# A change to a kernel

A Trainium2 kernel in raw Bass. Each change is traced through the code before it is run; then its result is given, and at the end why.

## The kernel

This version passes the check below. Parts that the changes do not touch are left out, as marked.

~~~python
from contextlib import ExitStack
import concourse.bass as bass
from concourse import mybir
ALU = mybir.AluOpType
ACT = mybir.ActivationFunctionType
F32 = mybir.dt.float32
F32R = mybir.dt.float32r
P = 128
D = 1024
ND = D // P
TOKENS = 2048
T = 512
CHUNKS = TOKENS // T
NS = 16
RANK = 32
HID = 2752
NH = -(-HID // P)
LORA = 16
LORA_AT = HID % P
EPS = 1e-5
PAIRS = ND // 2
GROUPS = NS * PAIRS
LOG1P = [0.9999999403953552, -0.4999949336051941, 0.3331909477710724, -0.24842961132526398,
         0.19105929136276245, -0.13663087785243988, 0.07822412997484207, -0.029504142701625824,
         0.005232425406575203]
MOD_ORDER = [1, 0, 2, 3, 4, 5]
CA, SA, GA, SB, CB, GB = range(6)
MOD_SLOTS = 16
PARTS = [(0, 7), (7, 14), (14, NH)]
PART_MAX = 8
UNITS = [("lora_a", 0, 0)]
for part, (k0, k1) in enumerate(PARTS):
# ... lines 33 to 35 left out
NU = len(UNITS)
GU_COLS = (ND + 1) * P
LA_COLS = 2 * 2 * LORA
TD_COLS = LORA_AT + LORA
SLOT = GU_COLS
RAW_SLOTS, HI_SLOTS = 2, 3
AHEAD_SPLIT, AHEAD_LOAD = 2, 4
assert NU % RAW_SLOTS == 0 and NU % HI_SLOTS == 0 and NU % 2 == 0
def unit_at(*unit):
    return UNITS.index(unit)
def unit_cols(u):
    kind, part, _ = UNITS[u % NU]
    n = PARTS[part][1] - PARTS[part][0]
    return {"lora_a": ND * LA_COLS, "gate": GU_COLS, "up": GU_COLS, "lora_down": n * TD_COLS, "down": n * P}[kind]
POLY = 3
PIECES = [((None, 0), 20)]
def norm_pieces(n):
    at = [(n * PAIRS + q) for q in range(PAIRS)]
    return ([((None, 0), 6 * n), (("sums", n), 0.1), ((None, 0), 8)] + [(("center", k), 1.3) for k in at] + [((None, 0), 6), (("squares", n), 0.1)]
            + [((None, 0), 8), (("rstd", n), 4)] + [(("norm", k), 1.3) for k in at])
# ... lines 56 to 62 left out
for g in range(GROUPS):
    PIECES += [(("states", g), 1.3), (("group", g), 2.5)]
PIECES += norm_pieces(1) + [(("h2", q), 0.5) for q in range(PAIRS)]
SCAN_SHARE = 0.985
def unit_passes(u):
    kind, part, _ = UNITS[u]
    n = PARTS[part][1] - PARTS[part][0]
# ... lines 70 to 78 left out
            at[u].append(piece)
        done += w
    return at
PIECES_ALONE = [piece for piece, _ in PIECES if piece[0] is not None]
SCAN_AT = scan_at()
def build(nc, x_c, mod_w, cT, ident, x_proj, dt_proj, dt_bias, a_log, d_vec, w_la, w_gu, w_td, w_dn, out_c):
    acc_dram = nc.dram_tensor("acc_scratch", (CHUNKS, P, ND, T), F32, kind="Internal").ap()
    with ExitStack() as ctx:
        def sb(name, shape, dt=F32, to=ctx):
            return to.enter_context(nc.sbuf_tensor(name, shape, dt))
        def sem(name):
            return ctx.enter_context(nc.semaphore(name))
        y = sb("y", [P, ND, T])
        hb = sb("hb", [P, ND, T])
        dtb = sb("dtb", [P, ND, T])
        ring = sb("ring", [P, 3, 2, T])
        xs = sb("xs", [P, T], F32R)
        xdt = sb("xdt", [RANK, T])
        hst = sb("hst", [P, NS * ND])
        sel = sb("sel", [P, 64], F32R)
        xpw = sb("xpw", [P, ND, P])
        dtw = sb("dtw", [RANK, D])
# ... lines 101 to 106 left out
        epsc = sb("epsc", [P, 1])
        identf = sb("identf", [P, 64])
        raw = sb("raw", [P, RAW_SLOTS, SLOT])
        whi = sb("whi", [P, HI_SLOTS, SLOT], F32R)
        wlo = sb("wlo", [P, HI_SLOTS, SLOT], F32R)
        ts = sb("ts", [LA_COLS, T], F32R)
        tda = sb("tda", [P, T])
        hid = sb("hid", [P, 2, T])
        pin = sb("pin", [P, 2, T])
        pout = sb("pout", [P, 2, T])
        with ExitStack() as early:
            modw = sb("modw", [P, MOD_SLOTS, ND, P], to=early)
        xhi = sb("xhi", [P, ND, T], F32R)
        xlo = sb("xlo", [P, ND, T], F32R)
        hhi = sb("hhi", [P, PART_MAX, T], F32R)
        hlo = sb("hlo", [P, PART_MAX, T], F32R)
        FP = ctx.enter_context(nc.psum_tensor("FP", [P, 2, T], F32))
        DA = ctx.enter_context(nc.psum_tensor("DA", [P, 2, T], F32))
        BB = ctx.enter_context(nc.psum_tensor("BB", [P, 2, T], F32))
        CC = ctx.enter_context(nc.psum_tensor("CC", [P, 2, T], F32))
        d_const, d_x, d_x2 = sem("const_loaded"), sem("x_loaded"), sem("x2_stored")
        d_modw = [sem(f"modw_loaded{s}") for s in range(MOD_SLOTS)]
        d_raw = [sem(f"raw_loaded{s}") for s in range(RAW_SLOTS)]
        d_pin = [sem(f"part_in_loaded{s}") for s in range(2)]
        d_pout = [sem(f"part_out_stored{s}") for s in range(2)]
        pe_sums, pe_xp, pe_dt, pe_bc = sem("sums_ready"), sem("xproj_ready"), sem("dt_raw_ready"), sem("bc_ready")
        pe_unit, pe_mod = sem("unit_done"), sem("mod_ready")
        a_step, a_sq, a_seed, a_h = sem("scalar_step"), sem("squares_ready"), sem("rsqrt_seed_ready"), sem("h_ready")
        a_h2, a_xs, a_sp = sem("h2_hi_ready"), sem("xs_rounded"), sem("softplus_parts_ready")
        a_da = [sem(f"decay{a}_ready") for a in range(2)]
        a_hi, a_th, a_hh, a_ls = sem("weight_hi_ready"), sem("tanh_ready"), sem("hidden_hi_ready"), sem("lora_rounded")
        a_const = sem("scalar_const_ready")
        v_const, v_step, v_mod = sem("vector_const_ready"), sem("vector_step"), sem("mod_vectors_ready")
        v_center, v_norm, v_xs, v_yinit = sem("centered"), sem("normed"), sem("xs_split"), sem("y_started")
        v_dt, v_dbx, v_hc, v_save = sem("dt_u_ready"), sem("dbx_ready"), sem("state_c_ready"), sem("state_kept")
        v_scan = [sem(f"scan{a}_done") for a in range(2)]
        v_used, v_c, v_hlo = sem("unit_used"), sem("silu_c_half"), sem("lora_lo_ready")
        g_lo, g_add, g_hlo, g_h2 = sem("weight_lo_ready"), sem("y_added"), sem("hidden_lo_ready"), sem("h2_lo_ready")
        N_CONST = 7 * 16
        N_HID = NH + 1
        tmp = [ring[:, 0, 0, :], ring[:, 0, 1, :], ring[:, 1, 0, :], ring[:, 1, 1, :]]
        def pair(t, q):
            return t[:, 2 * q:2 * q + 2, :]
        def over_pair(bank):
            return bank.unsqueeze(1).to_broadcast([P, 2, T])
        def used_by(c, n):
            return c * NU + n + 1
        def done_by(c, n):
            return c * NU + n + 1
        def split_by(c, n):
            return c * NH + n + 1
        def stored_by(c, n):
            return (c * 12 + n + 1) * 16
        def modc(which, i):
            return mod[:, which, i:i + 1]
        def down_seq(part, m):
            return m % 2, part * (ND // 2) + m // 2
        block = ctx.enter_context(nc.Block())
        @block.sync
        def _(sp):
            def load_raw(c, u):
                kind, part, j = UNITS[u % NU]
                k0, k1 = PARTS[part]
                src = {"lora_a": lambda: w_la, "gate": lambda: w_gu[j, 0], "up": lambda: w_gu[j, 1],
                       "lora_down": lambda: w_td[:, k0:k1, :], "down": lambda: w_dn[j, :, k0:k1, :]}[kind]()
                dst = raw[:, u % RAW_SLOTS, 0:unit_cols(u)]
                if len(src.shape) == 3:
                    dst = dst.rearrange("p (k m) -> p k m", k=k1 - k0)
                if c is not None:
                    sp.wait_ge(a_hi, c * NU + u - 1)
                    sp.wait_ge(g_lo, c * NU + u - 1)
                sp.dma_start(dst, src).then_inc(d_raw[u % RAW_SLOTS], 16)
            def store_x2(c):
                sp.wait_ge(g_add, (c + 1) * GROUPS)
                sp.dma_start(acc_dram[c], y[:, :, :]).then_inc(d_x2, 16)
            def load_x(c):
                sp.wait_ge(d_x2, c * 16)
                sp.wait_ge(v_center, 16 * c)
                sp.dma_start(y[:, :, :], x_c[c]).then_inc(d_x, 16)
            def load_part(c, part, m):
                s, k = down_seq(part, m)
                if m >= 2:
                    sp.wait_ge(v_used, used_by(c, unit_at("down", part, m - 2) + 1))
                elif part:
                    sp.wait_ge(v_used, used_by(c, unit_at("down", part - 1, m + ND - 2) + 1))
                else:
                    sp.wait_ge(v_used, used_by(c, 0))
                if part == 0:
                    sp.wait_ge(d_x2, (c + 1) * 16)
                else:
                    sp.wait_ge(d_pout[s], stored_by(c, k - 3))
                sp.dma_start(pin[:, s, :], acc_dram[c, :, m, :]).then_inc(d_pin[s], 16)
            def store_part(c, part, m):
                s, _ = down_seq(part, m)
                to = out_c if part == 2 else acc_dram
                sp.wait_ge(v_used, used_by(c, unit_at("down", part, m) + 1))
                sp.dma_start(to[c, :, m, :], pout[:, s, :]).then_inc(d_pout[s], 16)
            def units(c, scan):
                for u in range(NU):
                    if scan or u + AHEAD_LOAD < NU:
                        load_raw(c, u + AHEAD_LOAD)
                    kind, part, m = UNITS[u]
                    if kind == "down":
                        load_part(c, part, m)
                    if u >= 2 and UNITS[u - 2][0] == "down":
                        store_part(c, *UNITS[u - 2][1:])
                    if scan and ("sums", 1) in SCAN_AT[u]:
                        store_x2(c + 1)
                for u in (NU - 2, NU - 1):
                    store_part(c, *UNITS[u][1:])
            for s in range(2):
                sp.sem_inc(d_pout[s], 16)
            sp.dma_start(vec[:, 2, :], cT).then_inc(d_const, 16)
            sp.dma_start(y[:, :, :], x_c[0]).then_inc(d_x, 16)
# ... lines 221 to 226 left out
            for n in range(6 * ND):
                if n >= MOD_SLOTS:
                    sp.wait_ge(pe_mod, n - MOD_SLOTS + 1)
                sp.dma_start(modw[:, n % MOD_SLOTS, :, :], mod_w[n]).then_inc(d_modw[n % MOD_SLOTS], 16)
                if n == MOD_SLOTS:
                    for u in range(RAW_SLOTS):
                        load_raw(None, u)
            for u in range(RAW_SLOTS, AHEAD_LOAD):
                load_raw(0, u)
            store_x2(0)
            with sp.Fori(0, CHUNKS - 1) as c:
                load_x(c + 1)
                units(c, True)
            units(CHUNKS - 1, False)
            sp.wait_ge(d_x2, CHUNKS * 16)
            for s in range(2):
                sp.wait_ge(d_pout[s], stored_by(CHUNKS, 0))
        @block.tensor
        def _(pe):
            def sums(c, k, of, bank):
                for i in range(ND):
                    last = nc.tensor.matmul(bank, ones[:, :], of[:, i, :], start=(i == 0), stop=(i == ND - 1))
                last.then_inc(pe_sums, 1)
            def scan_piece(c, kind, n):
                if kind == "sums":
                    if n == 0:
                        pe.wait_ge(d_x, (c + 1) * 16)
                    else:
                        pe.wait_ge(g_add, (c + 1) * GROUPS)
                        pe.wait_ge(v_hc, (c + 1) * GROUPS)
                    sums(c, n, y, BB[:, 0, :])
                elif kind == "squares":
                    pe.wait_ge(a_sq, 8 * c + 4 * n + 4)
                    sums(c, n, dtb, BB[:, 1, :])
                elif kind == "project":
                    pe.wait_ge(a_h, PAIRS * (c + 1))
                    for i in range(ND):
                        last = nc.tensor.matmul(CC[:, 0, :], xpw[:, i, :], hb[:, i, :], start=(i == 0), stop=(i == ND - 1))
                    last.then_inc(pe_xp, 1)
                elif kind == "dt":
                    pe.wait_ge(a_xs, c + 1)
                    pe.wait_ge(a_sp, c * PAIRS + n)
                    for a in range(2):
                        i = 2 * n + a
                        last = nc.tensor.matmul(DA[:, a, :], dtw[:, i * P:(i + 1) * P], xdt[:, :], start=True, stop=True)
                    last.then_inc(pe_dt, 1)
                elif (kind, n) == ("states", 0) or kind == "group" and n % PAIRS == 1 and n + PAIRS < GROUPS:
                    s = 0 if kind == "states" else n // PAIRS + 1
                    if s == 0:
                        pe.wait_ge(v_xs, c + 1)
                    elif s >= 2:
                        pe.wait_ge(v_hc, c * GROUPS + PAIRS * (s - 1))
                    for bank, row in ((BB, RANK + s), (CC, RANK + NS + s)):
                        last = nc.tensor.matmul(bank[:, s % 2, :], sel[:, row:row + 1].to_broadcast([P, P]), xs[:, :],
                                                start=True, stop=True)
                    last.then_inc(pe_bc, 1)
            def products(out, pairs, start=True, stop=True):
                n = len(pairs)
                for k, ((w_hi, w_lo), (x_hi, x_lo)) in enumerate(pairs):
                    for e, (w, x) in enumerate(((w_hi, x_hi), (w_hi, x_lo), (w_lo, x_hi))):
                        last = nc.tensor.matmul(out, w, x, start=(start and k == 0 and e == 0),
                                                stop=(stop and k == n - 1 and e == 2))
                return last
            def unit(c, u):
                kind, part, j = UNITS[u]
                s, bank = u % HI_SLOTS, FP[:, u % 2, :]
                hi, lo = whi[:, s, :], wlo[:, s, :]
                k0, k1 = PARTS[part]
                pe.wait_ge(g_lo, c * NU + u + 1)
                pe.wait_ge(v_used, used_by(c, max(0, u - 1)))
                if kind == "lora_a":
                    pe.wait_ge(a_h2, PAIRS * (c + 1))
                    pe.wait_ge(g_h2, PAIRS * (c + 1))
                    last = products(FP[0:LA_COLS, u % 2, :], [
                        ((hi[:, k * LA_COLS:(k + 1) * LA_COLS], lo[:, k * LA_COLS:(k + 1) * LA_COLS]),
                         (xhi[:, k, :], xlo[:, k, :])) for k in range(ND)])
                elif kind in ("gate", "up"):
# ... lines 304 to 312 left out
                else:
                    w = TD_COLS if kind == "lora_down" else P
                    if kind == "lora_down":
                        pe.wait_ge(g_hlo, split_by(c, k1 - (part == 2)))
                    pairs = [((hi[:, k * w:(k + 1) * w], lo[:, k * w:(k + 1) * w]), (hhi[:, (k0 + k) % PART_MAX, :], hlo[:, (k0 + k) % PART_MAX, :]))
                             for k in range(k1 - k0)]
                    out = FP[0:w, u % 2, :]
                    products(out, pairs[:-1], stop=False)
                    if part == 2 and kind == "lora_down":
                        pe.wait_ge(g_hlo, split_by(c, k1))
# ... lines 323 to 338 left out
            for kind, n in PIECES_ALONE:
                if (kind, n) == ("project", 0):
                    mods(0, 3 * ND)
                if (kind, n) == ("group", 2 * PAIRS):
                    mods(3 * ND, 6 * ND)
                scan_piece(0, kind, n)
            pe.wait_ge(v_mod, 2)
# ... lines 346 to 352 left out
        @block.scalar
        def _(act):
            PER = 2 * 2 + PAIRS + 1
            def scan_piece(c, kind, n):
                if kind == "center":
                    q = n % PAIRS
                    act.wait_ge(v_center, 16 * c + 2 * n + 2)
                    nc.scalar.activation(pair(dtb, q), pair(hb, q), ACT.Square).then_inc(a_sq, 1)
                elif kind == "rstd":
                    at = c * PER + (2 + PAIRS) * n
                    act.wait_ge(pe_sums, 4 * c + 2 * n + 2)
                    nc.scalar.activation(tmp[0], BB[:, 1, :], ACT.Ln, scale=1.0 / D, bias=epsc[:, :]).then_inc(a_step, 1)
                    act.wait_ge(a_step, at + 1)
                    nc.scalar.activation(tmp[1], tmp[0], ACT.Exp, scale=-0.5).then_inc(a_step, 1)
                    act.wait_ge(a_step, at + 2)
# ... lines 368 to 390 left out
                elif kind == "project":
                    act.wait_ge(pe_xp, c + 1)
                    if not (isinstance(c, int) and c == 0):
                        act.wait_ge(pe_bc, c * NS)
                        act.wait_ge(pe_dt, c * PAIRS)
                    nc.scalar.activation(xs[:, :], CC[:, 0, :], ACT.Copy)
                    nc.scalar.activation(xdt[:, :], CC[0:RANK, 0, :], ACT.Copy).then_inc(a_xs, 1)
                elif kind == "dt":
                    act.wait_ge(pe_dt, c * PAIRS + n + 1)
                    if n >= 2:
# ... lines 401 to 408 left out
                elif kind == "states":
                    s, q = divmod(n, PAIRS)
                    if s == 0:
                        act.wait_ge(v_dt, c * PAIRS + q + 1)
                    for a in range(2):
                        i = 2 * q + a
                        act.wait_ge(v_scan[a], c * GROUPS + n)
                        nc.scalar.activation(DA[:, a, :], dtb[:, i, :], ACT.Exp,
# ... lines 417 to 420 left out
                if not first:
                    act.wait_ge(pe_unit, done_by(c, max(0, u - HI_SLOTS + 1)))
                nc.scalar.activation(whi[:, s, 0:w], raw[:, r, 0:w], ACT.Copy).then_inc(a_hi, 1)
            def before(c, u):
                kind, part, j = UNITS[u - 1]
                bank = (u - 1) % 2
                if kind == "lora_a":
                    act.wait_ge(pe_unit, done_by(c, u))
                    nc.scalar.activation(ts[:, :], FP[0:LA_COLS, bank, :], ACT.Copy).then_inc(a_ls, 1)
# ... lines 430 to 446 left out
            nc.scalar.activation(sel[:, :], identf[:, :], ACT.Copy).then_inc(a_const, 1)
            for kind, n in PIECES_ALONE:
                scan_piece(0, kind, n)
                if (kind, n) == ("group", 3 * PAIRS):
                    for u in range(AHEAD_SPLIT):
                        split_hi(0, u, first=True)
            with act.Fori(0, CHUNKS - 1) as c:
# ... lines 454 to 469 left out
        def _(dve):
            PER = 2 * 3 + PAIRS * (len(LOG1P) + 1)
            V = nc.vector
            def dbx(c, g):
                s, q = divmod(g, PAIRS)
                if q == 0:
                    dve.wait_ge(pe_bc, c * NS + s + 1)
                if g >= 3:
                    dve.wait_ge(g_add, c * GROUPS + g - 2)
                V.tensor_tensor(ring[:, g % 3, :, :], pair(hb, q), over_pair(BB[:, s % 2, :]), ALU.mult).then_inc(v_dbx, 1)
            def scan_piece(c, kind, n):
                if kind == "center":
                    ln, q = divmod(n, PAIRS)
                    if q == 0:
                        dve.wait_ge(pe_sums, 4 * c + 2 * ln + 1)
                        if ln == 0 and not (isinstance(c, int) and c == 0):
                            dve.wait_ge(g_h2, PAIRS * c)
                    V.scalar_tensor_tensor(out=pair(hb, q), in0=over_pair(BB[:, 0, :]), scalar=-1.0 / D,
                                           in1=pair(y, q), op0=ALU.mult, op1=ALU.add).then_inc(v_center, 2)
                elif kind == "rstd":
                    at = c * PER + (3 + PAIRS * (len(LOG1P) + 1)) * n
                    dve.wait_ge(a_seed, 2 * c + n + 1)
                    V.tensor_scalar(tmp[3], BB[:, 1, :], 1.0 / D, EPS, ALU.mult, ALU.add).then_inc(v_step, 1)
                    dve.wait_ge(v_step, at + 1)
                    V.scalar_tensor_tensor(out=tmp[3], in0=tmp[3], scalar=-0.5, in1=tmp[2], op0=ALU.mult, op1=ALU.mult).then_inc(v_step, 1)
                    dve.wait_ge(v_step, at + 2)
# ... lines 496 to 506 left out
                    last.then_inc(v_yinit, 1)
                elif kind == "split":
                    dve.wait_ge(a_xs, c + 1)
                    V.tensor_tensor(xs[64:128, :], CC[64:128, 0, :], xs[64:128, :].bitcast(F32), ALU.subtract).then_inc(v_xs, 1)
                elif kind == "poly":
                    n, k0 = divmod(n, POLY)
                    at = c * PER + 3 + n * (len(LOG1P) + 1)
# ... lines 514 to 546 left out
                elif kind == "group":
# ... lines 548 to 551 left out
                    for a in range(2):
                        dve.wait_ge(v_scan[a], c * GROUPS + n + 1)
                    V.tensor_copy(hst[:, s * ND + 2 * q:s * ND + 2 * q + 2], buf[:, :, T - 1]).then_inc(v_save, 1)
                    dve.wait_ge(v_save, c * GROUPS + n + 1)
                    V.tensor_tensor(buf, buf, over_pair(CC[:, s % 2, :]), ALU.mult).then_inc(v_hc, 1)
            def used(c, u):
                kind, part, j = UNITS[u - 1]
                bank = (u - 1) % 2
                h = hid[:, j % 2, :]
                if kind == "lora_a":
                    dve.wait_ge(a_ls, c + 1)
# ... lines 563 to 580 left out
                else:
# ... lines 582 to 584 left out
                        V.tensor_tensor(hlo[at, k, :], hid[at, NH % 2, :], hhi[at, k, :].bitcast(F32), ALU.subtract).then_inc(v_hlo, 1)
                    s, k = down_seq(part, j)
                    dve.wait_ge(pe_unit, done_by(c, u))
                    dve.wait_ge(d_pin[s], (c * 12 + k + 1) * 16)
                    dve.wait_ge(d_pout[s], stored_by(c, k))
                    V.scalar_tensor_tensor(out=pout[:, s, :], in0=FP[:, bank, :], scalar=modc(GB, j), in1=pin[:, s, :],
                                           op0=ALU.mult, op1=ALU.add).then_inc(v_used, 1)
# ... lines 592 to 644 left out
        def _(pool):
            G = nc.gpsimd
            def scan_piece(c, kind, n):
                if kind == "group":
                    q = n % PAIRS
                    pool.wait_ge(v_hc, c * GROUPS + n + 1)
                    if n >= PAIRS:
                        pool.wait_ge(g_add, c * GROUPS + n - PAIRS + 1)
                    G.tensor_tensor(pair(y, q), pair(y, q), ring[:, n % 3, :, :], ALU.add).then_inc(g_add, 1)
                elif kind == "h2":
                    pool.wait_ge(a_h2, PAIRS * c + n + 1)
                    G.tensor_tensor(pair(xlo, n), pair(hb, n), pair(xhi, n).bitcast(F32), ALU.subtract).then_inc(g_h2, 1)
            def split_lo(c, u):
                s, r, w = u % HI_SLOTS, u % RAW_SLOTS, unit_cols(u)
                pool.wait_ge(a_hi, c * NU + u + 1)
                G.tensor_tensor(wlo[:, s, 0:w], raw[:, r, 0:w], whi[:, s, 0:w].bitcast(F32), ALU.subtract).then_inc(g_lo, 1)
            def after(c, u):
# ... lines 662 to 666 left out
            pool.sem_inc(g_hlo, 1)
            for kind, n in PIECES_ALONE:
                scan_piece(0, kind, n)
                if (kind, n) == ("group", 3 * PAIRS):
                    for u in range(AHEAD_SPLIT):
                        split_lo(0, u)
            with pool.Fori(0, CHUNKS - 1) as c:
# ... lines 674 to 684 left out
LAST_UP = max(u for u, unit in enumerate(UNITS) if unit[0] == "up")
def layout(L0_attn_x, L0_attn_A_log, L0_attn_D, L0_attn_x_proj_w, L0_attn_dt_proj_w, L0_attn_dt_proj_b,
# ... lines 687 to 689 left out
    def columns(v):
        return v.reshape(ND, P).T
# ... lines 692 to 696 left out
    wm = L0_wmod.reshape(ND, P, 6, ND, P)[:, :, MOD_ORDER].transpose(2, 3, 1, 0, 4).reshape(6 * ND, P, ND, P)
# ... lines 698 to 708 left out
    down = np.zeros((D, NH * P), f)
# ... lines 710 to 713 left out
    down_a[LORA_AT:, :HID] = L0_ffn_down_a
    w_td = down_a.reshape(TD_COLS, NH, P).transpose(2, 1, 0)
    return {
        "x_c": L0_attn_x[0].reshape(CHUNKS, T, ND, P).transpose(0, 3, 2, 1), "mod_w": wm, "cT": columns(L0_c[0]), "ident": np.concatenate([np.eye(64, dtype=f)] * 2),
        "x_proj": xp, "dt_proj": L0_attn_dt_proj_w.T, "dt_bias": columns(L0_attn_dt_proj_b),
        "a_log": L0_attn_A_log.reshape(ND, P, NS).transpose(1, 0, 2).reshape(P, ND * NS), "d_vec": columns(L0_attn_D),
        "w_la": w_la, "w_gu": w_gu.reshape(NH, 2, P, GU_COLS), "w_td": w_td, "w_dn": w_dn,
    }
def kernel(**inputs):
# ... lines 723 to 727 left out
    args = {n: nc.dram_tensor(n, a.shape, F32, kind="ExternalInput").ap() for n, a in arrays.items()}
    out_c = nc.dram_tensor("out_c", (CHUNKS, P, ND, T), F32, kind="ExternalOutput").ap()
# ... lines 730 to 733 left out
~~~

## The check

Each version is built for the chip and then run in the instruction-level simulator with its race detector on. The run must end, and the outputs must be finite and agree with the reference within bounds. A version can fail by a data race, a semaphore race, a deadlock, NaN or inf, wrong values, a read of memory that it has not written, or a refusal by the build. The simulator fills memory that was never written with NaN and refuses most reads of bytes that still belong to an earlier tile. The race detector takes semaphore waits and drains, with what follows from them, as order. Queue order serves between TensorE's matmuls and transposes, except in the row-tile case below; on another engine it does not order a compute instruction's write after an earlier compute instruction's read, whatever the distance. It also counts as data races, when nothing orders them, two engines on one PSUM bank and 32-partition quadrant, reads included; two matmuls from different row tiles of one tiling mode into one bank and quadrant; and two Pool instructions in which different Q7 cores both read or both write the same 16 partitions, the cores being counted from each operand's start partition. A wait on an engine's compute instruction covers its earlier compute instructions. Most reads of SBUF or PSUM bytes last written under another tensor's name are refused, padding included.

## Change 1, to the kernel above

~~~diff
--- before.py
+++ after.py
@@ -20,6 +20,7 @@
 EPS = 1e-5
 PAIRS = ND // 2
 GROUPS = NS * PAIRS
+POOL_GROUPS = list(range(3, GROUPS - 4, 4))
 LOG1P = [0.9999999403953552, -0.4999949336051941, 0.3331909477710724, -0.24842961132526398,
          0.19105929136276245, -0.13663087785243988, 0.07822412997484207, -0.029504142701625824,
          0.005232425406575203]
@@ -40,7 +41,11 @@
 SLOT = GU_COLS
 RAW_SLOTS, HI_SLOTS = 2, 3
 AHEAD_SPLIT, AHEAD_LOAD = 2, 4
-assert NU % RAW_SLOTS == 0 and NU % HI_SLOTS == 0 and NU % 2 == 0
+BANKS = 4
+STAGES = 3
+PER_STAGE = len(PARTS) * ND // STAGES
+assert PER_STAGE * STAGES == len(PARTS) * ND
+assert NU % RAW_SLOTS == 0 and NU % HI_SLOTS == 0 and NU % BANKS == 0
 def unit_at(*unit):
     return UNITS.index(unit)
 def unit_cols(u):
@@ -48,7 +53,7 @@
     n = PARTS[part][1] - PARTS[part][0]
     return {"lora_a": ND * LA_COLS, "gate": GU_COLS, "up": GU_COLS, "lora_down": n * TD_COLS, "down": n * P}[kind]
 POLY = 3
-PIECES = [((None, 0), 20)]
+PIECES = []
 def norm_pieces(n):
     at = [(n * PAIRS + q) for q in range(PAIRS)]
     return ([((None, 0), 6 * n), (("sums", n), 0.1), ((None, 0), 8)] + [(("center", k), 1.3) for k in at] + [((None, 0), 6), (("squares", n), 0.1)]
@@ -63,7 +68,7 @@
 for g in range(GROUPS):
     PIECES += [(("states", g), 1.3), (("group", g), 2.5)]
 PIECES += norm_pieces(1) + [(("h2", q), 0.5) for q in range(PAIRS)]
-SCAN_SHARE = 0.985
+SCAN_SHARE = 0.95
 def unit_passes(u):
     kind, part, _ = UNITS[u]
     n = PARTS[part][1] - PARTS[part][0]
@@ -79,9 +84,21 @@
             at[u].append(piece)
         done += w
     return at
+SCAN_AT = scan_at()
+FIRST_GROUP_UNIT = next(u for u, pieces in enumerate(SCAN_AT) if ("group", 0) in pieces)
+CACHED = list(range(FIRST_GROUP_UNIT + 2, FIRST_GROUP_UNIT + 2 + 2 * 22, 2))
+NC = len(CACHED)
+PREP_AT = {}
+for i in range(NC):
+    PREP_AT.setdefault(("dt", i // 3) if i < 3 * PAIRS else ("group", 3 * (i - 3 * PAIRS)), []).append(i)
+START_AT = ("group", 10 * PAIRS)
+def made_before(u):
+    return u - sum(k < u for k in CACHED)
+def cached_before(u, s):
+    return sum(k < u and k % HI_SLOTS == s for k in CACHED)
 PIECES_ALONE = [piece for piece, _ in PIECES if piece[0] is not None]
-SCAN_AT = scan_at()
 def build(nc, x_c, mod_w, cT, ident, x_proj, dt_proj, dt_bias, a_log, d_vec, w_la, w_gu, w_td, w_dn, out_c):
+    lo_dram = nc.dram_tensor("lo_scratch", (NC, P, SLOT), F32, kind="Internal").ap()
     acc_dram = nc.dram_tensor("acc_scratch", (CHUNKS, P, ND, T), F32, kind="Internal").ap()
     with ExitStack() as ctx:
         def sb(name, shape, dt=F32, to=ctx):
@@ -94,6 +111,8 @@
         ring = sb("ring", [P, 3, 2, T])
         xs = sb("xs", [P, T], F32R)
         xdt = sb("xdt", [RANK, T])
+        b_row = sb("b_row", [P, 2, T])
+        c_row = sb("c_row", [P, 2, T])
         hst = sb("hst", [P, NS * ND])
         sel = sb("sel", [P, 64], F32R)
         xpw = sb("xpw", [P, ND, P])
@@ -112,29 +131,33 @@
         ts = sb("ts", [LA_COLS, T], F32R)
         tda = sb("tda", [P, T])
         hid = sb("hid", [P, 2, T])
-        pin = sb("pin", [P, 2, T])
-        pout = sb("pout", [P, 2, T])
+        pin = sb("pin", [P, STAGES, T])
+        pout = sb("pout", [P, STAGES, T])
         with ExitStack() as early:
             modw = sb("modw", [P, MOD_SLOTS, ND, P], to=early)
         xhi = sb("xhi", [P, ND, T], F32R)
         xlo = sb("xlo", [P, ND, T], F32R)
         hhi = sb("hhi", [P, PART_MAX, T], F32R)
         hlo = sb("hlo", [P, PART_MAX, T], F32R)
-        FP = ctx.enter_context(nc.psum_tensor("FP", [P, 2, T], F32))
+        FP = ctx.enter_context(nc.psum_tensor("FP", [P, BANKS, T], F32))
         DA = ctx.enter_context(nc.psum_tensor("DA", [P, 2, T], F32))
-        BB = ctx.enter_context(nc.psum_tensor("BB", [P, 2, T], F32))
-        CC = ctx.enter_context(nc.psum_tensor("CC", [P, 2, T], F32))
+        BC = ctx.enter_context(nc.psum_tensor("BC", [P, 2, T], F32))
         d_const, d_x, d_x2 = sem("const_loaded"), sem("x_loaded"), sem("x2_stored")
         d_modw = [sem(f"modw_loaded{s}") for s in range(MOD_SLOTS)]
+        d_prep = [sem(f"prep_loaded{s}") for s in range(RAW_SLOTS)]
+        d_prep_out = [sem(f"prep_stored{s}") for s in range(HI_SLOTS)]
+        d_lo = [sem(f"weight_lo_loaded{s}") for s in range(HI_SLOTS)]
         d_raw = [sem(f"raw_loaded{s}") for s in range(RAW_SLOTS)]
-        d_pin = [sem(f"part_in_loaded{s}") for s in range(2)]
-        d_pout = [sem(f"part_out_stored{s}") for s in range(2)]
+        d_pin = [sem(f"part_in_loaded{s}") for s in range(STAGES)]
+        d_pout = [sem(f"part_out_stored{s}") for s in range(STAGES)]
         pe_sums, pe_xp, pe_dt, pe_bc = sem("sums_ready"), sem("xproj_ready"), sem("dt_raw_ready"), sem("bc_ready")
         pe_unit, pe_mod = sem("unit_done"), sem("mod_ready")
         a_step, a_sq, a_seed, a_h = sem("scalar_step"), sem("squares_ready"), sem("rsqrt_seed_ready"), sem("h_ready")
         a_h2, a_xs, a_sp = sem("h2_hi_ready"), sem("xs_rounded"), sem("softplus_parts_ready")
         a_da = [sem(f"decay{a}_ready") for a in range(2)]
         a_hi, a_th, a_hh, a_ls = sem("weight_hi_ready"), sem("tanh_ready"), sem("hidden_hi_ready"), sem("lora_rounded")
+        g_hc, a_bc = sem("state_c_ready_by_gpsimd"), sem("bc_copied")
+        a_prep, g_prep = sem("prep_hi_ready"), sem("prep_lo_ready")
         a_const = sem("scalar_const_ready")
         v_const, v_step, v_mod = sem("vector_const_ready"), sem("vector_step"), sem("mod_vectors_ready")
         v_center, v_norm, v_xs, v_yinit = sem("centered"), sem("normed"), sem("xs_split"), sem("y_started")
@@ -156,26 +179,50 @@
         def split_by(c, n):
             return c * NH + n + 1
         def stored_by(c, n):
-            return (c * 12 + n + 1) * 16
+            return (c * PER_STAGE + n + 1) * 16
+        def lo_made(c, u):
+            return c * (NU - NC) + made_before(u)
+        def lo_loaded(c, u):
+            s = u % HI_SLOTS
+            return (c * cached_before(NU, s) + cached_before(u, s) + 1) * 16
         def modc(which, i):
             return mod[:, which, i:i + 1]
         def down_seq(part, m):
-            return m % 2, part * (ND // 2) + m // 2
+            n = part * ND + m
+            return n % STAGES, n // STAGES
         block = ctx.enter_context(nc.Block())
         @block.sync
         def _(sp):
             def load_raw(c, u):
+                src, dst = unit_weights(u)
+                if c is not None:
+                    if u - RAW_SLOTS in CACHED:
+                        sp.wait_ge(a_hi, c * NU + u - 1)
+                    else:
+                        sp.wait_ge(g_lo, lo_made(c, u - 1))
+                sp.dma_start(dst, src).then_inc(d_raw[u % RAW_SLOTS], 16)
+            def load_lo(c, u):
+                s, w = u % HI_SLOTS, unit_cols(u)
+                sp.wait_ge(pe_unit, done_by(c, u - HI_SLOTS + 1))
+                sp.dma_start(wlo[:, s, 0:w].bitcast(F32), lo_dram[CACHED.index(u), :, 0:w]).then_inc(d_lo[s], 16)
+            def unit_weights(u):
                 kind, part, j = UNITS[u % NU]
                 k0, k1 = PARTS[part]
                 src = {"lora_a": lambda: w_la, "gate": lambda: w_gu[j, 0], "up": lambda: w_gu[j, 1],
                        "lora_down": lambda: w_td[:, k0:k1, :], "down": lambda: w_dn[j, :, k0:k1, :]}[kind]()
                 dst = raw[:, u % RAW_SLOTS, 0:unit_cols(u)]
-                if len(src.shape) == 3:
-                    dst = dst.rearrange("p (k m) -> p k m", k=k1 - k0)
-                if c is not None:
-                    sp.wait_ge(a_hi, c * NU + u - 1)
-                    sp.wait_ge(g_lo, c * NU + u - 1)
-                sp.dma_start(dst, src).then_inc(d_raw[u % RAW_SLOTS], 16)
+                return src, dst if len(src.shape) == 2 else dst.rearrange("p (k m) -> p k m", k=k1 - k0)
+            def load_prep(i):
+                if i >= RAW_SLOTS:
+                    sp.wait_ge(g_prep, i - RAW_SLOTS + 1)
+                src, dst = unit_weights(CACHED[i])
+                into = raw[:, i % RAW_SLOTS, 0:unit_cols(CACHED[i])]
+                into = into if len(dst.shape) == 2 else into.rearrange("p (k m) -> p k m", k=dst.shape[1])
+                sp.dma_start(into, src).then_inc(d_prep[i % RAW_SLOTS], 16)
+            def store_prep(i):
+                w = unit_cols(CACHED[i])
+                sp.wait_ge(g_prep, i + 1)
+                sp.dma_start(lo_dram[i, :, 0:w], wlo[:, i % HI_SLOTS, 0:w].bitcast(F32)).then_inc(d_prep_out[i % HI_SLOTS], 16)
             def store_x2(c):
                 sp.wait_ge(g_add, (c + 1) * GROUPS)
                 sp.dma_start(acc_dram[c], y[:, :, :]).then_inc(d_x2, 16)
@@ -184,17 +231,17 @@
                 sp.wait_ge(v_center, 16 * c)
                 sp.dma_start(y[:, :, :], x_c[c]).then_inc(d_x, 16)
             def load_part(c, part, m):
-                s, k = down_seq(part, m)
-                if m >= 2:
-                    sp.wait_ge(v_used, used_by(c, unit_at("down", part, m - 2) + 1))
-                elif part:
-                    sp.wait_ge(v_used, used_by(c, unit_at("down", part - 1, m + ND - 2) + 1))
+                n = part * ND + m
+                s = n % STAGES
+                if n >= STAGES:
+                    sp.wait_ge(v_used, used_by(c, unit_at("down", *divmod(n - STAGES, ND)) + 1))
                 else:
                     sp.wait_ge(v_used, used_by(c, 0))
                 if part == 0:
                     sp.wait_ge(d_x2, (c + 1) * 16)
                 else:
-                    sp.wait_ge(d_pout[s], stored_by(c, k - 3))
+                    before = n - ND
+                    sp.wait_ge(d_pout[before % STAGES], stored_by(c, before // STAGES + 1))
                 sp.dma_start(pin[:, s, :], acc_dram[c, :, m, :]).then_inc(d_pin[s], 16)
             def store_part(c, part, m):
                 s, _ = down_seq(part, m)
@@ -203,18 +250,20 @@
                 sp.dma_start(to[c, :, m, :], pout[:, s, :]).then_inc(d_pout[s], 16)
             def units(c, scan):
                 for u in range(NU):
+                    if u + 1 < NU and UNITS[u + 1][0] == "down":
+                        load_part(c, *UNITS[u + 1][1:])
                     if scan or u + AHEAD_LOAD < NU:
                         load_raw(c, u + AHEAD_LOAD)
-                    kind, part, m = UNITS[u]
-                    if kind == "down":
-                        load_part(c, part, m)
-                    if u >= 2 and UNITS[u - 2][0] == "down":
-                        store_part(c, *UNITS[u - 2][1:])
+                    if u and UNITS[u - 1][0] == "down":
+                        store_part(c, *UNITS[u - 1][1:])
+                    if u + AHEAD_SPLIT in CACHED:
+                        load_lo(c, u + AHEAD_SPLIT)
                     if scan and ("sums", 1) in SCAN_AT[u]:
                         store_x2(c + 1)
-                for u in (NU - 2, NU - 1):
-                    store_part(c, *UNITS[u][1:])
-            for s in range(2):
+                    if scan and ("norm", PAIRS) in SCAN_AT[u]:
+                        load_x(c + 2)
+                store_part(c, *UNITS[NU - 1][1:])
+            for s in range(STAGES):
                 sp.sem_inc(d_pout[s], 16)
             sp.dma_start(vec[:, 2, :], cT).then_inc(d_const, 16)
             sp.dma_start(y[:, :, :], x_c[0]).then_inc(d_x, 16)
@@ -228,18 +277,25 @@
                 if n >= MOD_SLOTS:
                     sp.wait_ge(pe_mod, n - MOD_SLOTS + 1)
                 sp.dma_start(modw[:, n % MOD_SLOTS, :, :], mod_w[n]).then_inc(d_modw[n % MOD_SLOTS], 16)
-                if n == MOD_SLOTS:
-                    for u in range(RAW_SLOTS):
-                        load_raw(None, u)
+            for i in range(NC):
+                load_prep(i)
+                if i:
+                    store_prep(i - 1)
+            store_prep(NC - 1)
+            for s in range(HI_SLOTS):
+                sp.wait_ge(d_prep_out[s], 16 * len(range(s, NC, HI_SLOTS)))
+            for u in range(RAW_SLOTS):
+                load_raw(None, u)
             for u in range(RAW_SLOTS, AHEAD_LOAD):
                 load_raw(0, u)
             store_x2(0)
+            load_x(1)
             with sp.Fori(0, CHUNKS - 1) as c:
-                load_x(c + 1)
                 units(c, True)
             units(CHUNKS - 1, False)
             sp.wait_ge(d_x2, CHUNKS * 16)
-            for s in range(2):
+            sp.wait_ge(d_x, (CHUNKS + 1) * 16)
+            for s in range(STAGES):
                 sp.wait_ge(d_pout[s], stored_by(CHUNKS, 0))
         @block.tensor
         def _(pe):
@@ -253,15 +309,14 @@
                         pe.wait_ge(d_x, (c + 1) * 16)
                     else:
                         pe.wait_ge(g_add, (c + 1) * GROUPS)
-                        pe.wait_ge(v_hc, (c + 1) * GROUPS)
-                    sums(c, n, y, BB[:, 0, :])
+                    sums(c, n, y, BC[:, 0, :])
                 elif kind == "squares":
                     pe.wait_ge(a_sq, 8 * c + 4 * n + 4)
-                    sums(c, n, dtb, BB[:, 1, :])
+                    sums(c, n, dtb, BC[:, 1, :])
                 elif kind == "project":
                     pe.wait_ge(a_h, PAIRS * (c + 1))
                     for i in range(ND):
-                        last = nc.tensor.matmul(CC[:, 0, :], xpw[:, i, :], hb[:, i, :], start=(i == 0), stop=(i == ND - 1))
+                        last = nc.tensor.matmul(BC[:, 1, :], xpw[:, i, :], hb[:, i, :], start=(i == 0), stop=(i == ND - 1))
                     last.then_inc(pe_xp, 1)
                 elif kind == "dt":
                     pe.wait_ge(a_xs, c + 1)
@@ -270,14 +325,14 @@
                         i = 2 * n + a
                         last = nc.tensor.matmul(DA[:, a, :], dtw[:, i * P:(i + 1) * P], xdt[:, :], start=True, stop=True)
                     last.then_inc(pe_dt, 1)
-                elif (kind, n) == ("states", 0) or kind == "group" and n % PAIRS == 1 and n + PAIRS < GROUPS:
+                elif (kind, n) == ("states", 0) or kind == "group" and n % PAIRS == 2 and n + PAIRS < GROUPS:
                     s = 0 if kind == "states" else n // PAIRS + 1
                     if s == 0:
                         pe.wait_ge(v_xs, c + 1)
-                    elif s >= 2:
-                        pe.wait_ge(v_hc, c * GROUPS + PAIRS * (s - 1))
-                    for bank, row in ((BB, RANK + s), (CC, RANK + NS + s)):
-                        last = nc.tensor.matmul(bank[:, s % 2, :], sel[:, row:row + 1].to_broadcast([P, P]), xs[:, :],
+                    else:
+                        pe.wait_ge(a_bc, c * NS + s)
+                    for b, row in ((0, RANK + s), (1, RANK + NS + s)):
+                        last = nc.tensor.matmul(BC[:, b, :], sel[:, row:row + 1].to_broadcast([P, P]), xs[:, :],
                                                 start=True, stop=True)
                     last.then_inc(pe_bc, 1)
             def products(out, pairs, start=True, stop=True):
@@ -289,15 +344,19 @@
                 return last
             def unit(c, u):
                 kind, part, j = UNITS[u]
-                s, bank = u % HI_SLOTS, FP[:, u % 2, :]
+                s, bank = u % HI_SLOTS, FP[:, u % BANKS, :]
                 hi, lo = whi[:, s, :], wlo[:, s, :]
                 k0, k1 = PARTS[part]
-                pe.wait_ge(g_lo, c * NU + u + 1)
-                pe.wait_ge(v_used, used_by(c, max(0, u - 1)))
+                pe.wait_ge(a_hi, c * NU + u + 1)
+                if u in CACHED:
+                    pe.wait_ge(d_lo[u % HI_SLOTS], lo_loaded(c, u))
+                else:
+                    pe.wait_ge(g_lo, lo_made(c, u + 1))
+                pe.wait_ge(v_used, used_by(c, max(0, u - BANKS + 1)))
                 if kind == "lora_a":
                     pe.wait_ge(a_h2, PAIRS * (c + 1))
                     pe.wait_ge(g_h2, PAIRS * (c + 1))
-                    last = products(FP[0:LA_COLS, u % 2, :], [
+                    last = products(FP[0:LA_COLS, u % BANKS, :], [
                         ((hi[:, k * LA_COLS:(k + 1) * LA_COLS], lo[:, k * LA_COLS:(k + 1) * LA_COLS]),
                          (xhi[:, k, :], xlo[:, k, :])) for k in range(ND)])
                 elif kind in ("gate", "up"):
@@ -316,7 +375,7 @@
                         pe.wait_ge(g_hlo, split_by(c, k1 - (part == 2)))
                     pairs = [((hi[:, k * w:(k + 1) * w], lo[:, k * w:(k + 1) * w]), (hhi[:, (k0 + k) % PART_MAX, :], hlo[:, (k0 + k) % PART_MAX, :]))
                              for k in range(k1 - k0)]
-                    out = FP[0:w, u % 2, :]
+                    out = FP[0:w, u % BANKS, :]
                     products(out, pairs[:-1], stop=False)
                     if part == 2 and kind == "lora_down":
                         pe.wait_ge(g_hlo, split_by(c, k1))
@@ -339,7 +398,7 @@
             for kind, n in PIECES_ALONE:
                 if (kind, n) == ("project", 0):
                     mods(0, 3 * ND)
-                if (kind, n) == ("group", 2 * PAIRS):
+                if (kind, n) == ("dt", 2):
                     mods(3 * ND, 6 * ND)
                 scan_piece(0, kind, n)
             pe.wait_ge(v_mod, 2)
@@ -353,6 +412,12 @@
         @block.scalar
         def _(act):
             PER = 2 * 2 + PAIRS + 1
+            def copy_bc(c, s):
+                act.wait_ge(pe_bc, c * NS + s + 1)
+                if s >= 2 or not isinstance(c, int):
+                    act.wait_ge(g_add, c * GROUPS + PAIRS * max(0, s - 1))
+                nc.scalar.activation(b_row[:, s % 2, :], BC[:, 0, :], ACT.Copy)
+                nc.scalar.activation(c_row[:, s % 2, :], BC[:, 1, :], ACT.Copy).then_inc(a_bc, 1)
             def scan_piece(c, kind, n):
                 if kind == "center":
                     q = n % PAIRS
@@ -361,7 +426,7 @@
                 elif kind == "rstd":
                     at = c * PER + (2 + PAIRS) * n
                     act.wait_ge(pe_sums, 4 * c + 2 * n + 2)
-                    nc.scalar.activation(tmp[0], BB[:, 1, :], ACT.Ln, scale=1.0 / D, bias=epsc[:, :]).then_inc(a_step, 1)
+                    nc.scalar.activation(tmp[0], BC[:, 1, :], ACT.Ln, scale=1.0 / D, bias=epsc[:, :]).then_inc(a_step, 1)
                     act.wait_ge(a_step, at + 1)
                     nc.scalar.activation(tmp[1], tmp[0], ACT.Exp, scale=-0.5).then_inc(a_step, 1)
                     act.wait_ge(a_step, at + 2)
@@ -393,8 +458,8 @@
                     if not (isinstance(c, int) and c == 0):
                         act.wait_ge(pe_bc, c * NS)
                         act.wait_ge(pe_dt, c * PAIRS)
-                    nc.scalar.activation(xs[:, :], CC[:, 0, :], ACT.Copy)
-                    nc.scalar.activation(xdt[:, :], CC[0:RANK, 0, :], ACT.Copy).then_inc(a_xs, 1)
+                    nc.scalar.activation(xs[:, :], BC[:, 1, :], ACT.Copy)
+                    nc.scalar.activation(xdt[:, :], BC[0:RANK, 1, :], ACT.Copy).then_inc(a_xs, 1)
                 elif kind == "dt":
                     act.wait_ge(pe_dt, c * PAIRS + n + 1)
                     if n >= 2:
@@ -410,6 +475,10 @@
                     s, q = divmod(n, PAIRS)
                     if s == 0:
                         act.wait_ge(v_dt, c * PAIRS + q + 1)
+                    if n == 0:
+                        copy_bc(c, 0)
+                    elif q == PAIRS - 1 and s + 1 < NS:
+                        copy_bc(c, s + 1)
                     for a in range(2):
                         i = 2 * q + a
                         act.wait_ge(v_scan[a], c * GROUPS + n)
@@ -421,9 +490,15 @@
                 if not first:
                     act.wait_ge(pe_unit, done_by(c, max(0, u - HI_SLOTS + 1)))
                 nc.scalar.activation(whi[:, s, 0:w], raw[:, r, 0:w], ACT.Copy).then_inc(a_hi, 1)
+            def prep_hi(i):
+                w = unit_cols(CACHED[i])
+                act.wait_ge(d_prep[i % RAW_SLOTS], 16 * (i // RAW_SLOTS + 1))
+                if i >= HI_SLOTS:
+                    act.wait_ge(g_prep, i - HI_SLOTS + 1)
+                nc.scalar.activation(whi[:, i % HI_SLOTS, 0:w], raw[:, i % RAW_SLOTS, 0:w], ACT.Copy).then_inc(a_prep, 1)
             def before(c, u):
                 kind, part, j = UNITS[u - 1]
-                bank = (u - 1) % 2
+                bank = (u - 1) % BANKS
                 if kind == "lora_a":
                     act.wait_ge(pe_unit, done_by(c, u))
                     nc.scalar.activation(ts[:, :], FP[0:LA_COLS, bank, :], ACT.Copy).then_inc(a_ls, 1)
@@ -447,7 +522,10 @@
             nc.scalar.activation(sel[:, :], identf[:, :], ACT.Copy).then_inc(a_const, 1)
             for kind, n in PIECES_ALONE:
                 scan_piece(0, kind, n)
-                if (kind, n) == ("group", 3 * PAIRS):
+                for i in PREP_AT.get((kind, n), []):
+                    prep_hi(i)
+                if (kind, n) == START_AT:
+                    act.wait_ge(g_prep, NC)
                     for u in range(AHEAD_SPLIT):
                         split_hi(0, u, first=True)
             with act.Fori(0, CHUNKS - 1) as c:
@@ -473,10 +551,10 @@
             def dbx(c, g):
                 s, q = divmod(g, PAIRS)
                 if q == 0:
-                    dve.wait_ge(pe_bc, c * NS + s + 1)
+                    dve.wait_ge(a_bc, c * NS + s + 1)
                 if g >= 3:
                     dve.wait_ge(g_add, c * GROUPS + g - 2)
-                V.tensor_tensor(ring[:, g % 3, :, :], pair(hb, q), over_pair(BB[:, s % 2, :]), ALU.mult).then_inc(v_dbx, 1)
+                V.tensor_tensor(ring[:, g % 3, :, :], pair(hb, q), over_pair(b_row[:, s % 2, :]), ALU.mult).then_inc(v_dbx, 1)
             def scan_piece(c, kind, n):
                 if kind == "center":
                     ln, q = divmod(n, PAIRS)
@@ -484,12 +562,12 @@
                         dve.wait_ge(pe_sums, 4 * c + 2 * ln + 1)
                         if ln == 0 and not (isinstance(c, int) and c == 0):
                             dve.wait_ge(g_h2, PAIRS * c)
-                    V.scalar_tensor_tensor(out=pair(hb, q), in0=over_pair(BB[:, 0, :]), scalar=-1.0 / D,
+                    V.scalar_tensor_tensor(out=pair(hb, q), in0=over_pair(BC[:, 0, :]), scalar=-1.0 / D,
                                            in1=pair(y, q), op0=ALU.mult, op1=ALU.add).then_inc(v_center, 2)
                 elif kind == "rstd":
                     at = c * PER + (3 + PAIRS * (len(LOG1P) + 1)) * n
                     dve.wait_ge(a_seed, 2 * c + n + 1)
-                    V.tensor_scalar(tmp[3], BB[:, 1, :], 1.0 / D, EPS, ALU.mult, ALU.add).then_inc(v_step, 1)
+                    V.tensor_scalar(tmp[3], BC[:, 1, :], 1.0 / D, EPS, ALU.mult, ALU.add).then_inc(v_step, 1)
                     dve.wait_ge(v_step, at + 1)
                     V.scalar_tensor_tensor(out=tmp[3], in0=tmp[3], scalar=-0.5, in1=tmp[2], op0=ALU.mult, op1=ALU.mult).then_inc(v_step, 1)
                     dve.wait_ge(v_step, at + 2)
@@ -507,7 +585,7 @@
                     last.then_inc(v_yinit, 1)
                 elif kind == "split":
                     dve.wait_ge(a_xs, c + 1)
-                    V.tensor_tensor(xs[64:128, :], CC[64:128, 0, :], xs[64:128, :].bitcast(F32), ALU.subtract).then_inc(v_xs, 1)
+                    V.tensor_tensor(xs[64:128, :], BC[64:128, 1, :], xs[64:128, :].bitcast(F32), ALU.subtract).then_inc(v_xs, 1)
                 elif kind == "poly":
                     n, k0 = divmod(n, POLY)
                     at = c * PER + 3 + n * (len(LOG1P) + 1)
@@ -552,11 +630,13 @@
                     for a in range(2):
                         dve.wait_ge(v_scan[a], c * GROUPS + n + 1)
                     V.tensor_copy(hst[:, s * ND + 2 * q:s * ND + 2 * q + 2], buf[:, :, T - 1]).then_inc(v_save, 1)
+                    if n in POOL_GROUPS:
+                        return
                     dve.wait_ge(v_save, c * GROUPS + n + 1)
-                    V.tensor_tensor(buf, buf, over_pair(CC[:, s % 2, :]), ALU.mult).then_inc(v_hc, 1)
+                    V.tensor_tensor(buf, buf, over_pair(c_row[:, s % 2, :]), ALU.mult).then_inc(v_hc, 1)
             def used(c, u):
                 kind, part, j = UNITS[u - 1]
-                bank = (u - 1) % 2
+                bank = (u - 1) % BANKS
                 h = hid[:, j % 2, :]
                 if kind == "lora_a":
                     dve.wait_ge(a_ls, c + 1)
@@ -585,7 +665,7 @@
                         V.tensor_tensor(hlo[at, k, :], hid[at, NH % 2, :], hhi[at, k, :].bitcast(F32), ALU.subtract).then_inc(v_hlo, 1)
                     s, k = down_seq(part, j)
                     dve.wait_ge(pe_unit, done_by(c, u))
-                    dve.wait_ge(d_pin[s], (c * 12 + k + 1) * 16)
+                    dve.wait_ge(d_pin[s], (c * PER_STAGE + k + 1) * 16)
                     dve.wait_ge(d_pout[s], stored_by(c, k))
                     V.scalar_tensor_tensor(out=pout[:, s, :], in0=FP[:, bank, :], scalar=modc(GB, j), in1=pin[:, s, :],
                                            op0=ALU.mult, op1=ALU.add).then_inc(v_used, 1)
@@ -647,14 +727,28 @@
             def scan_piece(c, kind, n):
                 if kind == "group":
                     q = n % PAIRS
-                    pool.wait_ge(v_hc, c * GROUPS + n + 1)
+                    if n in POOL_GROUPS:
+                        buf = ring[:, n % 3, :, :]
+                        pool.wait_ge(v_save, c * GROUPS + n + 1)
+                        G.tensor_tensor(buf, buf, over_pair(c_row[:, n // PAIRS % 2, :]), ALU.mult).then_inc(g_hc, 1)
+                        pool.wait_ge(g_hc, c * len(POOL_GROUPS) + POOL_GROUPS.index(n) + 1)
+                    else:
+                        pool.wait_ge(v_hc, c * (GROUPS - len(POOL_GROUPS)) + sum(k not in POOL_GROUPS for k in range(n + 1)))
                     if n >= PAIRS:
                         pool.wait_ge(g_add, c * GROUPS + n - PAIRS + 1)
                     G.tensor_tensor(pair(y, q), pair(y, q), ring[:, n % 3, :, :], ALU.add).then_inc(g_add, 1)
                 elif kind == "h2":
                     pool.wait_ge(a_h2, PAIRS * c + n + 1)
                     G.tensor_tensor(pair(xlo, n), pair(hb, n), pair(xhi, n).bitcast(F32), ALU.subtract).then_inc(g_h2, 1)
+            def prep_lo(i):
+                s, w = i % HI_SLOTS, unit_cols(CACHED[i])
+                pool.wait_ge(a_prep, i + 1)
+                if i >= HI_SLOTS:
+                    pool.wait_ge(d_prep_out[s], 16 * (i // HI_SLOTS))
+                G.tensor_tensor(wlo[:, s, 0:w], raw[:, i % RAW_SLOTS, 0:w], whi[:, s, 0:w].bitcast(F32), ALU.subtract).then_inc(g_prep, 1)
             def split_lo(c, u):
+                if u in CACHED:
+                    return
                 s, r, w = u % HI_SLOTS, u % RAW_SLOTS, unit_cols(u)
                 pool.wait_ge(a_hi, c * NU + u + 1)
                 G.tensor_tensor(wlo[:, s, 0:w], raw[:, r, 0:w], whi[:, s, 0:w].bitcast(F32), ALU.subtract).then_inc(g_lo, 1)
@@ -667,7 +761,11 @@
             pool.sem_inc(g_hlo, 1)
             for kind, n in PIECES_ALONE:
                 scan_piece(0, kind, n)
-                if (kind, n) == ("group", 3 * PAIRS):
+                for i in PREP_AT.get((kind, n), []):
+                    prep_lo(i)
+                if (kind, n) == START_AT:
+                    for s in range(HI_SLOTS):
+                        pool.wait_ge(d_prep_out[s], 16 * len(range(s, NC, HI_SLOTS)))
                     for u in range(AHEAD_SPLIT):
                         split_lo(0, u)
             with pool.Fori(0, CHUNKS - 1) as c:
@@ -714,7 +812,7 @@
     down_a[LORA_AT:, :HID] = L0_ffn_down_a
     w_td = down_a.reshape(TD_COLS, NH, P).transpose(2, 1, 0)
     return {
-        "x_c": L0_attn_x[0].reshape(CHUNKS, T, ND, P).transpose(0, 3, 2, 1), "mod_w": wm, "cT": columns(L0_c[0]), "ident": np.concatenate([np.eye(64, dtype=f)] * 2),
+        "x_c": np.concatenate([L0_attn_x[0].reshape(CHUNKS, T, ND, P).transpose(0, 3, 2, 1), np.zeros((1, P, ND, T), f)]), "mod_w": wm, "cT": columns(L0_c[0]), "ident": np.concatenate([np.eye(64, dtype=f)] * 2),
         "x_proj": xp, "dt_proj": L0_attn_dt_proj_w.T, "dt_bias": columns(L0_attn_dt_proj_b),
         "a_log": L0_attn_A_log.reshape(ND, P, NS).transpose(1, 0, 2).reshape(P, ND * NS), "d_vec": columns(L0_attn_D),
         "w_la": w_la, "w_gu": w_gu.reshape(NH, 2, P, GU_COLS), "w_td": w_td, "w_dn": w_dn,
~~~

### Trace

1. The hunks in order.
 - `POOL_GROUPS`: groups 3, 7, ..., 59.
 - `BANKS = 4`, `STAGES = 3`, `PER_STAGE`: FP banks and staging slots.
 - `PIECES = []`, `SCAN_SHARE = 0.95`: placement of scan pieces.
 - `CACHED`, `PREP_AT`, `START_AT`, `made_before`, `cached_before`: 22 units whose low half is kept in `lo_dram`.
 - `b_row`, `c_row` are new; `pin`, `pout` get 3 slots; `FP` gets 4 banks; `BC` replaces `BB` and `CC`.
 - New semaphores `d_prep`, `d_prep_out`, `d_lo`, `g_hc`, `a_bc`, `a_prep`, `g_prep`.
 - SP: `load_raw` waits, `load_lo`, prep loads and stores, part staging, earlier `load_x`.
 - PE: BC banks, `a_bc` waits, `v_hc` waits removed, deeper FP lead, `mods(3 * ND, 6 * ND)` at ("dt", 2).
 - ACT: `copy_bc`, `prep_hi`. DVE: rows read from SBUF, some multiplies dropped. Pool: those multiplies, `prep_lo`, skipped `split_lo`.
 - `x_c` gains a zero chunk.

2. Space. PSUM: FP 4 + DA 2 + BC 2 = 8 banks, exactly full. SBUF, printed tensors per partition: y, hb, dtb 49152; ring 12288; xs, xdt 4096; hst, sel 768; xpw, dtw 8192; epsc, identf 260; raw 9216; whi, wlo 27648; ts, tda, hid 8192; b_row, c_row 8192; pin, pout 12288; modw or its 65536-byte successors. The sum is 205828 of about 212,800. Six omitted lines must fit in about 7,000 bytes. Of what they hold, only `ones`, `vec` and `mod` can be named from their uses, and none looks large. Their exact total is not printed.

3. Does BC reuse lose an order? State 0 waits `v_xs`, and `split` waited `a_xs`, which covers both ACT reads of BC bank 1. State s>=1 waits `a_bc >= c*16+s`, so the copies of state s-1 are finished. `sums` of norm 1 waits all 64 `g_add`; these follow the DVE chain that waited `a_bc` of state 15. `sums` of the next chunk waits `d_x`, and `load_x` waits `v_center 16 * c`, so the centers have read bank 0. `squares` waits `a_sq`, after the earlier ACT and DVE reads of bank 1. Closed by those waits, and for `project` by its `a_h` wait.

4. Can `copy_bc` overwrite a row still in use? Slot s%2 was used by state s-2. The wait is `g_add >= c*64 + 4*(s-1)`, which is every add through state s-2. For s=5 that is 16, groups 0..15, states 0..3. In the looped chunks s=0 and s=1 wait for c*64, the whole previous chunk. Both reads, the DVE one and the Pool one, precede those adds.

5. Does it deadlock? ACT copies state s+1 at ("states", 4s+3), before its `v_scan` waits. PE made it at ("group", 4s+2), needing `a_bc >= s+1`, the copy made at states 4s-1. The adds needed are groups up to 4s-1. DVE's `dbx` of group 4s+4 waits for this copy. The call sites of `dbx` are omitted. If it is called one or two groups ahead inside the group piece, the scan of 4s+1 that ACT needs is already done. No cycle shows in printed lines.

6. Pool multiply: group 3 waits `v_save 4`, so the scans and the DVE copy of the last column are finished. It multiplies ring slot 0 in place, waits `g_hc 1`, then adds. Operands are SBUF, legal for Pool. The other groups wait `v_hc` by c*49 plus the count of non-Pool groups, matching 64-15=49. Ring reuse still waits `g_add`. PE's old `v_hc` waits are removed; an omitted `v_hc` wait cannot be judged.

7. Prep start. SP reaches `load_prep(0)` only after modw n=47, which needs `pe_mod >= 32`. ACT blocks on `prep_hi(0)` after ("dt", 0). PE ("dt", 1) needs `a_sp >= 1`, which ACT's dt 0 piece gives by its place in the order (the inc is omitted). `mods(24, 48)` comes before PE's dt 2 wait for `a_sp >= 2`. So `pe_mod` rises and prep starts. The PSUM target of `mods` is omitted; it formerly ran inside the scan, where DA, BB and CC were live.

8. Prep slots. i=3: `load_prep` waits `g_prep 2`, so raw slot 1 is free. `prep_hi(3)` waits `g_prep 1`, whi slot 0 free. `prep_lo(3)` waits `d_prep_out[0] >= 16`, store 0 landed. Last, i=21: slot 0 wait 16*7, stores 0,3,...,18, seven. SP ends with waits 128, 112, 112 for 8, 7, 7 stores, before any `load_lo`. ACT waits `g_prep 22`, Pool waits the stores, before units 0 and 1 reuse whi and wlo.

9. Main ring. `load_raw(0, 2)` waits `g_lo >= made_before(1) = 1`. For a cached unit u-2 the wait is `a_hi >= c*NU+u-1`, its only reader being ACT. Unit list: 1 + 44 + 3 + 24 = 72, divisible by 2, 3 and 4. Across the chunk edge, u=74 gives 73-22=51, unit 0 of the next chunk: 50+1. This needs all of `CACHED` below 72, that is `FIRST_GROUP_UNIT` <= 27. `scan_at` is partly omitted; groups take about 243 weight, norm 1 about 45, and the first norm about 37, so group 0 falls near a quarter of the passes, around unit 20. That holds.

10. `load_lo(c, u)` waits `done_by(c, u - 2)`. `before` uses `done_by(c, u)` for unit u-1, so the count carries one initial increment, and the wait means unit u-3 is finished, the last PE user of the wlo slot. It is issued at SP iteration u-2, after `load_raw(u+2)`, which for cached u needs only the hi half. PE waits `lo_loaded`. One load per slot semaphore is in flight.

11. Is DMA into wlo legal? The destination is bitcast to F32 and the source is F32, so no cast on SP arises; the Trainium skill's DMA page confines casts to GpSimd. The values were rounded by Pool earlier. Whether the build demands a rounding producer for an F32R matmul operand the Trainium skill does not say. This is the residual build risk.

12. Staging. n=3 waits use of n=0 at `used_by(unit + 1)`. Part 1, m=0: n=8, before=0, wait `stored_by(c, 1)` = (8c+2)*16; with the initial 16, that is store 0 landed. n=23: slot 2, k=7, `d_pin` (8c+8)*16. `store_part(u-1)` at iteration u follows `load_part` for u+1, and DVE's use of u-1 needs nothing SP issues later.

13. FP lead. PE waits `used_by(c, u - 3)`, units up to u-4 used, same bank modulo 4. Readers index by `(u - 1) % BANKS`. At u=1 the old wait was already `used_by(c, 0)`, so ts readiness never rested on it there.

14. `load_x(c + 2)` sits at ("norm", 4), after centers 4..7 and `store_x2(c + 1)`, and carries the same two waits as before. Its largest index is x_c[CHUNKS], the added zero chunk. The final `d_x` wait counts CHUNKS+1 loads. With share 0.95 the h2 pieces lie near 95% of the passes; the last up, unit 62, ends near 88%, so no h2 wait stands before it.

15. Weighing. No printed line gives a race, miscount or cycle. The riskiest new access is the DMA of `lo_dram` into wlo, closed for order by the `d_prep_out` waits, `pe_unit` and `d_lo`. What remains open is the F32R producer rule, the omitted SBUF tensors, the omitted `dbx` sites and the omitted PSUM target of `mods`. The forecast is a pass.

Verdict before the run: it passes the check (chance of passing: 75 in 100).

### Result

The version passed the check.

## Why change 1 passed

A near version failed with a data race:

~~~text
PsumBankConflict: PSUM bank conflict (core 0): DVE READ(CC) and the earlier Activation READ(CC) both use PSUM bank 6, partitions 0-31, and nothing orders them: the earlier instruction is Activation instruction #58 and engine DVE is only synchronized with Activation instructions through #54.
Prior Instruction I-6255 : ACT Activation wait:S[bc_ready]>=1 out=[dt.float32@c_copy_set:[[512, 128], [1, 512]]] in=[dt.float32@CC_set:[[1024, 128], [1, 512]], 0, 1, 0] func=ActivationFunctionType.Copy  update:S[c_copied]++1
[cut]
~~~

From that version to this one (the hunks that bear on the fault; 11 others are left out):

~~~diff
--- before.py
+++ after.py
@@ -111,5 +112,6 @@
         xs = sb("xs", [P, T], F32R)
         xdt = sb("xdt", [RANK, T])
-        c_copy = sb("c_copy", [P, T])
+        b_row = sb("b_row", [P, 2, T])
+        c_row = sb("c_row", [P, 2, T])
         hst = sb("hst", [P, NS * ND])
         sel = sb("sel", [P, 64], F32R)
@@ -138,8 +140,7 @@
         hhi = sb("hhi", [P, PART_MAX, T], F32R)
         hlo = sb("hlo", [P, PART_MAX, T], F32R)
-        FP = ctx.enter_context(nc.psum_tensor("FP", [P, 2, T], F32))
+        FP = ctx.enter_context(nc.psum_tensor("FP", [P, BANKS, T], F32))
         DA = ctx.enter_context(nc.psum_tensor("DA", [P, 2, T], F32))
-        BB = ctx.enter_context(nc.psum_tensor("BB", [P, 2, T], F32))
-        CC = ctx.enter_context(nc.psum_tensor("CC", [P, 2, T], F32))
+        BC = ctx.enter_context(nc.psum_tensor("BC", [P, 2, T], F32))
         d_const, d_x, d_x2 = sem("const_loaded"), sem("x_loaded"), sem("x2_stored")
         d_modw = [sem(f"modw_loaded{s}") for s in range(MOD_SLOTS)]
@@ -329,8 +330,8 @@
                     if s == 0:
                         pe.wait_ge(v_xs, c + 1)
-                    elif s >= 2:
-                        pe.wait_ge(g_add, c * GROUPS + PAIRS * (s - 1))
-                    for bank, row in ((BB, RANK + s), (CC, RANK + NS + s)):
-                        last = nc.tensor.matmul(bank[:, s % 2, :], sel[:, row:row + 1].to_broadcast([P, P]), xs[:, :],
+                    else:
+                        pe.wait_ge(a_bc, c * NS + s)
+                    for b, row in ((0, RANK + s), (1, RANK + NS + s)):
+                        last = nc.tensor.matmul(BC[:, b, :], sel[:, row:row + 1].to_broadcast([P, P]), xs[:, :],
                                                 start=True, stop=True)
                     last.then_inc(pe_bc, 1)
@@ -412,4 +413,10 @@
         def _(act):
             PER = 2 * 2 + PAIRS + 1
+            def copy_bc(c, s):
+                act.wait_ge(pe_bc, c * NS + s + 1)
+                if s >= 2 or not isinstance(c, int):
+                    act.wait_ge(g_add, c * GROUPS + PAIRS * max(0, s - 1))
+                nc.scalar.activation(b_row[:, s % 2, :], BC[:, 0, :], ACT.Copy)
+                nc.scalar.activation(c_row[:, s % 2, :], BC[:, 1, :], ACT.Copy).then_inc(a_bc, 1)
             def scan_piece(c, kind, n):
                 if kind == "center":
@@ -469,10 +476,8 @@
                     if s == 0:
                         act.wait_ge(v_dt, c * PAIRS + q + 1)
-                    if n + 1 in POOL_GROUPS:
-                        k = POOL_GROUPS.index(n + 1)
-                        act.wait_ge(pe_bc, c * NS + s + 1)
-                        if k or not isinstance(c, int):
-                            act.wait_ge(g_hc, c * len(POOL_GROUPS) + k)
-                        nc.scalar.activation(c_copy[:, :], CC[:, s % 2, :], ACT.Copy).then_inc(a_cc, 1)
+                    if n == 0:
+                        copy_bc(c, 0)
+                    elif q == PAIRS - 1 and s + 1 < NS:
+                        copy_bc(c, s + 1)
                     for a in range(2):
                         i = 2 * q + a
@@ -547,8 +552,8 @@
                 s, q = divmod(g, PAIRS)
                 if q == 0:
-                    dve.wait_ge(pe_bc, c * NS + s + 1)
+                    dve.wait_ge(a_bc, c * NS + s + 1)
                 if g >= 3:
                     dve.wait_ge(g_add, c * GROUPS + g - 2)
-                V.tensor_tensor(ring[:, g % 3, :, :], pair(hb, q), over_pair(BB[:, s % 2, :]), ALU.mult).then_inc(v_dbx, 1)
+                V.tensor_tensor(ring[:, g % 3, :, :], pair(hb, q), over_pair(b_row[:, s % 2, :]), ALU.mult).then_inc(v_dbx, 1)
             def scan_piece(c, kind, n):
                 if kind == "center":
@@ -629,8 +634,8 @@
                         return
                     dve.wait_ge(v_save, c * GROUPS + n + 1)
-                    V.tensor_tensor(buf, buf, over_pair(CC[:, s % 2, :]), ALU.mult).then_inc(v_hc, 1)
+                    V.tensor_tensor(buf, buf, over_pair(c_row[:, s % 2, :]), ALU.mult).then_inc(v_hc, 1)
             def used(c, u):
                 kind, part, j = UNITS[u - 1]
-                bank = (u - 1) % 2
+                bank = (u - 1) % BANKS
                 h = hid[:, j % 2, :]
                 if kind == "lora_a":
@@ -726,6 +731,5 @@
                         buf = ring[:, n % 3, :, :]
                         pool.wait_ge(v_save, c * GROUPS + n + 1)
-                        pool.wait_ge(a_cc, c * len(POOL_GROUPS) + POOL_GROUPS.index(n) + 1)
-                        G.tensor_tensor(buf, buf, over_pair(c_copy[:, :]), ALU.mult).then_inc(g_hc, 1)
+                        G.tensor_tensor(buf, buf, over_pair(c_row[:, n // PAIRS % 2, :]), ALU.mult).then_inc(g_hc, 1)
                         pool.wait_ge(g_hc, c * len(POOL_GROUPS) + POOL_GROUPS.index(n) + 1)
                     else:
~~~

The easiest place to break was the PSUM row of C values during the scan. In the near version two engines read it. ACT copied `CC[:, s % 2, :]` into `c_copy` for the Pool groups, while DVE multiplied the other groups by `over_pair(CC[:, s % 2, :])`.

The message names that pair of reads, both of `CC`. ACT's copy waited `bc_ready >= 1`, so it is state 0, which is bank 6 (FP 0-1, DA 2-3, BB 4-5, CC 6-7). DVE was ordered only through ACT instruction #54, and the copy is #58. The DVE read is likely the multiply of group 0 or 1: group 2 is scanned with decays that ACT makes after this copy.

The rule comes from the check's statement: two engines on one bank and quadrant conflict, reads included. The Trainium skill's PSUM page measured ScalarE-read with VectorE-read colliding on trn2.

Here `copy_bc` makes ACT the only scan reader of `BC`. DVE reads `b_row` in `dbx`, and both multiplies read `c_row` in SBUF. `dve.wait_ge(a_bc, c * NS + s + 1)` orders those reads after both copies. PE refills only after `pe.wait_ge(a_bc, c * NS + s)`. The `g_add` wait in `copy_bc` protects the double-buffered rows. DVE's remaining printed `BC` reads follow `pe_sums`, `a_seed` or `a_xs`.

The trace in hindsight. The forecast was right. Steps 3 and 4 did most of the work: `a_bc` frees the `BC` banks for PE, and `g_add` frees the row slots. Neither asked whether ACT and DVE could read one bank together, which is what the near version got wrong. Step 15 instead ranked the DMA into `wlo` as riskiest. So the reasons cover the real risk only in part.

The pass settles, for the build and simulator, step 11's doubt over a DMA-filled F32R operand and step 2's unseen SBUF lines. Step 5 rested on omitted `dbx` sites, step 7 on the omitted `mods` target, steps 9 and 14 on estimated unit positions, and steps 10 and 13 on inferred initial increments.

To carry over. When part of a loop's work moves to Pool and ACT must copy a PSUM row for it, check whether another engine still reads that bank unordered, since two reads conflict. Giving the bank one reader and letting the others use an SBUF copy behind its semaphore closes it.
